# A change to a kernel

A Trainium2 kernel in raw Bass. Each change is traced through the code before it is run; then its result is given, and at the end why.

## The inputs

From the reference program:

~~~python
kernel_name = 'mk_seq_postln_d2_jaxref_r8_37ae21'
~~~

The reference program's inputs, by name, type and shape:

~~~text
L0_attn_x: float32 [4, 1024, 128]
L0_attn_t: float32 [512, 128]
L0_ffn_w_shared_in: float32 [128, 256]
L0_ffn_w_shared_out: float32 [128, 128]
L0_ffn_w1_shared: float32 [128, 256]
L0_ffn_w2: float32 [8, 128, 128]
L0_ffn_w_gate: float32 [128, 8]
L0_ffn_gate_bias: float32 [8]
L1_attn_phazor: float32 [128, 2]
L1_attn_phazor_init: float32 [128, 2]
L1_attn_last_conv_re: float32 [128]
L1_attn_last_conv_im: float32 [128]
L1_ffn_w_shared_in: float32 [128, 256]
L1_ffn_w_shared_out: float32 [128, 128]
L1_ffn_w1_shared: float32 [128, 256]
L1_ffn_w2: float32 [8, 128, 128]
L1_ffn_w_gate: float32 [128, 8]
L1_ffn_gate_bias: float32 [8]
~~~

## The kernel

This version passes the check below. Parts that the changes do not touch are left out, as marked.

~~~python
import itertools
import numpy as np
import concourse.bass as bass
from concourse import mybir
from contextlib import ExitStack
F32 = mybir.dt.float32
ALU = mybir.AluOpType
ACT = mybir.ActivationFunctionType
AX = mybir.AxisListType
ADD, SUB, MUL = ALU.add, ALU.subtract, ALU.mult
P = 128
BATCH, TIME = 4, 1024
TAPS = 512
CHUNKS = TIME // P
WIDE = BATCH * P
HALF = WIDE // 2
GROUP = 512
TILES = GROUP // P
EXPERTS = 8
HALF_EXPERTS = EXPERTS // 2
EPS = 1e-5
# ... lines 22 to 25 left out
ROOT_P = float(1.0 / np.sqrt(P))
GROUPS = 2 * BATCH
UNITS = 2 * GROUPS
ROUTES = 2 * BATCH
NT = 2 * TILES
LAST = UNITS - 1
PARTS = 2
PART_AT = [0, TILES - 1, TILES]
LOGITS = NT * EXPERTS
STRIP = 32
STRIPS = P // STRIP
STRIP_TOKENS = NT * P // STRIPS
DOUBLINGS = 10
# ... lines 39 to 69 left out
FWD_PARTS = [(0, 4), (4, 8), (8, LOADED)]
FWD_SLOT = {3: (0, 1, 1, 14), 1: (2, 3, 3, 15), 5: (4, 5, 5, 16), 2: (6, 17, 7, 18), 4: (8, 19, 9, 20), 0: (10, 11, 12, 13)}
INV_SLOT = {3: (0, 1, 14, 0), 1: (2, 3, 3, 15), 5: (4, 5, 5, 16), 2: (6, 7, 17, 18), 4: (8, 9, 19, 20), 0: (10, 11, 12, 13)}
def loaded(matrices, slots):
    m = np.zeros((P, LOADED, P), np.float32)
    for k, four in slots.items():
        for which, slot in enumerate(four):
# ... lines 77 to 79 left out
def in_parts(rows, parts):
    return np.concatenate([rows[:, lo:hi].reshape(-1) for lo, hi in parts])
def constants():
    return {
        "fwd": in_parts(loaded(forward_matrices(), FWD_SLOT), FWD_PARTS),
        "inv": loaded(inverse_matrices(), INV_SLOT),
        "ident": np.eye(P, dtype=np.float32),
# ... lines 87 to 93 stand in the diff
U_READY = {1: "v1", 5: "v5", 3: "v3", 2: "v20", 4: "v40", 0: "v41"}
ROUTES_OF = [(0, 1), (2,), (3,), (4,), (5,), (6,), (7,)]
ROUTE_OF = {batch: r for r, batches in enumerate(ROUTES_OF) for batch in batches}
# ... lines 97 to 99 left out
X_ORDER = [0, 2, 6, 4, 1, 5, 7, 3]
X_PARTS = [(0, 4), (4, 7), (7, 8)]
T_ORDER = [0, 1, 3, 2]
T_READY = {1: "V1", 5: "V5", 3: "V3", 2: "re2", 4: "re4", 0: "k6"}
# ... lines 104 to 113 stand in the diff
def ln1_piece(k):
    return k if k < 2 else k // 2 + 1
TURNS = [[(turn[0], int(turn[1])) for turn in turns] for turns in (
# ... lines 117 to 138 left out
def build(nc, d, out):
    ctx = ExitStack()
    with ctx:
        def sb(name, shape, dt=F32):
            return ctx.enter_context(nc.sbuf_tensor(name, shape, dt))
        def sem(name):
            return ctx.enter_context(nc.semaphore(name))
        xy = sb("xy", [P, 2, CHUNKS, HALF])
        def y_at(batch, first, count):
            return xy[:, batch // 2, first:first + count, batch % 2 * P:(batch % 2 + 1) * P]
        def y_chunk(batch, chunk):
            return xy[:, batch // 2, chunk, batch % 2 * P:(batch % 2 + 1) * P]
        def home(n, first=0, count=TILES):
            return y_at(n % GROUPS // 2, n % 2 * TILES + first, count)
# ... lines 153 to 156 left out
            return [ap[:, i * size:(i + 1) * size] for i in range(n)]
        def tile_at(half, at, other=None):
            area = (first, second)[half][:, 0:10240].rearrange("p (i c) -> p i c", c=HALF)
# ... lines 160 to 167 stand in the diff
        spec = [[[f[28 + 2 * k + i] for i in range(2)] for k in range(BLOCKS)] for f in flat]
        prod = [[second[:, 10240 + (2 * r + i) * GROUP:10240 + (2 * r + i + 1) * GROUP] for i in range(2)] for r in range(2)]
        fwd = third[:, 0:3072].rearrange("p (n c) -> p n c", c=P)
        inv = third[:, 3072:6144].rearrange("p (n c) -> p n c", c=P)
        filt = third[:, 6144:8704].rearrange("p (n c) -> p n c", c=P)
        t_in = filt[:, 0:4]
        t_w = filt[:, 4:8]
        t_u = filt[:, 8:20].rearrange("p (k i) c -> p k i c", k=BLOCKS)
        t_spec = sb("t_spec", [P, 4 + 3 * (BLOCKS - 1), P])
        wbc = [first[:, i * 4096:(i + 1) * 4096].rearrange("p (e c) -> p e c", e=EXPERTS) for i in range(2)]
# ... lines 178 to 182 left out
        zT = blocks(second[:, 11264:12288], 2, GROUP)
        hs_more = sb("hs_more", [P, 2 * GROUP])
        hs = (blocks(third[:, 0:3072], 6, GROUP) + blocks(third[:, 6144:8704], 5, GROUP) + blocks(hs_more[:], 2, GROUP)
# ... lines 186 to 192 stand in the diff
        w_gate = [sb(f"w_gate{l}", [P, STRIP]) for l in range(2)]
        bias = [sb(f"bias{l}", [P, 1]) for l in range(2)]
        logit_rows = sb("logit_rows", [P, STRIP_TOKENS])
        w_mean = [sb(f"w_mean{l}", [P, 1 + EXPERTS]) for l in range(2)]
        xT = [sb(f"xT{k}", [P, GROUP]) for k in range(GROUPS)]
        shifted, expo, key, pick = (sb(n, [P, 2 * NT, EXPERTS]) for n in ("shifted", "expo", "key", "pick"))
        gate = sb("gate", [P, 4, EXPERTS, TILES])
        gateT = [sb(f"gateT{i}", [4 * EXPERTS * TILES, P]) for i in range(2)]
        peak, total, rtotal, top, peak2, top2 = (sb(n, [P, 2 * NT]) for n in ("peak", "total", "rtotal", "top", "peak2", "top2"))
        junk = [xT[4 + e // 3][:, e % 3 * P:(e % 3 + 1) * P] for e in range(1 + EXPERTS)]
        ssq, ve, rs = ([sb(f"{n}{i}", [P, TILES]) for i in range(2)] for n in ("ssq", "ve", "rs"))
        nm3, ssq3, ve3, rs3, sh3 = ([sb(f"{n}{i}", [P, TILES]) for i in range(2)]
# ... lines 205 to 209 left out
        half_neg, half_pos = sb("half_neg", [P, NT]), sb("half_pos", [P, 1])
# ... lines 211 to 217 left out
        factor = [xT[GROUPS - 2][:], xT[GROUPS - 1][:]]
        def table_tmp(j):
            return xT[4][:, 0:1 << j], xT[5][:, 0:1 << j]
        ps = [ctx.enter_context(nc.psum_tensor(f"ps{i}", [P, GROUP], F32)) for i in range(8)]
        def block_bank(half, kind, i):
            return ps[BANKS[half][TURNS[half].index((kind, i))]]
        t_ps = [ps[4], ps[5]]
# ... lines 225 to 230 stand in the diff
        r_turned = [ps[2][:, 0:2 * P] if r == 1 else route_ps[:, 2 * P:4 * P] for r in range(ROUTES)]
        def r_logit(r):
            return r_turned[r].rearrange("p (h j s) -> p j h s", h=2, j=STRIPS)[:, :, :, 0:EXPERTS]
        r_key, r_rest = route_ps[:, 0:2 * LOGITS], route_ps[:, 2 * LOGITS:4 * LOGITS]
        r_gateT = route_ps[:, 4 * LOGITS:4 * LOGITS + P]
        gates = nc.dram_tensor("gates", (ROUTES, 2 * EXPERTS * TILES, P), F32).ap()
        x_loaded = [[sem(f"x_loaded{h}_{n}") for n in range(len(X_PARTS))] for h in range(2)]
        t_loaded, param_loaded = sem("t_loaded"), sem("param_loaded")
        fwd_loaded = [sem(f"fwd_loaded{i}") for i in range(3)]
        fwd_made, inv_made = sem("fwd_made"), sem("inv_made")
        inv_loaded, const_loaded = sem("inv_loaded"), sem("const_loaded")
        weights_loaded = [sem(f"weights_loaded{l}") for l in range(2)]
        set_up, padded, rows_set = sem("set_up"), sem("padded"), sem("rows_set")
        tab_sums, factored = sem("tab_sums"), sem("factored")
        dve_t, fwd_step = sem("dve_t"), [sem(f"fwd_step{h}") for h in range(2)]
        unity_made, sums_done, sums_kept = sem("unity_made"), sem("sums_done"), sem("sums_kept")
        t_block, x_block, t_kept = sem("t_block"), sem("x_block"), sem("t_kept")
        products, spectra, z_block, z_kept = sem("products"), sem("spectra"), sem("z_block"), sem("z_kept")
        dve_inv, pool_inv = [sem(f"dve_inv{h}") for h in range(2)], sem("pool_inv")
        inv_scaled = sem("inv_scaled")
        pool_col, pool_tab, act_tab = sem("pool_col"), sem("pool_tab"), sem("act_tab")
        dve_ln1, pool_ln1 = sem("dve_ln1"), sem("pool_ln1")
        normed1 = [sem(f"normed1_{k}") for k in range(GROUPS)]
        mean_found, centred = sem("mean_found"), sem("centred")
        ch_ready, ch_copied = sem("ch_ready"), sem("ch_copied")
        logits_done, logits_kept, logits_turned = sem("logits_done"), sem("logits_kept"), sem("logits_turned")
# ... lines 257 to 268 stand in the diff
        def load_x(engine, half, part):
# ... lines 270 to 276 stand in the diff
        def load_fwd(engine, part):
            lo, hi = FWD_PARTS[part]
            source = d["fwd"][P * P * lo:P * P * hi].rearrange("(p n c) -> p n c", p=P, c=P)
            engine.dma_start(fwd[:, lo:hi], source).then_inc(fwd_loaded[part], 16)
# ... lines 281 to 289 left out
        def _(sp):
            sp.dma_start(t_in, d["L0_attn_t"]).then_inc(t_loaded, 16)
# ... lines 292 to 299 left out
            sp.dma_start(ident[:], d["ident"]).then_inc(const_loaded, 16)
            sp.dma_start(rank[:], d["rank"]).then_inc(const_loaded, 16)
            for l in range(2):
                name = f"L{l}_ffn_"
                sp.dma_start(w_sin[l][:], d[name + "w_shared_in"]).then_inc(weights_loaded[l], 16)
                sp.dma_start(w_rin[l][:], d[name + "w1_shared"]).then_inc(weights_loaded[l], 16)
                sp.dma_start(w_out[l][:, 0], d[name + "w_shared_out"]).then_inc(weights_loaded[l], 16)
                sp.dma_start(w_out[l][:, 1:], d[name + "w2"].rearrange("e h c -> h e c")).then_inc(weights_loaded[l], 16)
                sp.wait_ge(padded, 4)
                sp.dma_start(w_gate[l][:, 0:EXPERTS], d[name + "w_gate"]).then_inc(weights_loaded[l], 16)
                for j in range(STRIPS):
                    sp.dma_start(bias[l][STRIP * j:STRIP * j + EXPERTS],
                                 d[name + "gate_bias"].rearrange("(p o) -> p o", o=1)).then_inc(weights_loaded[l], 16)
            def write_gates(r):
                sp.wait_ge(gate_copied, r + 1)
# ... lines 315 to 326 stand in the diff
                    sp.wait_ge(gate_written[ROUTE_OF[r] % 2], 16 * (ROUTE_OF[r] // 2 + 1))
                if n >= 2:
                    sp.wait_ge(scaled, EXPERTS * (n - 2) + HALF_EXPERTS)
                spread_part(n, r, g, 0)
                if n >= 2:
                    sp.wait_ge(scaled, EXPERTS * (n - 1))
                spread_part(n, r, g, 1)
            def store(n):
                sp.wait_ge(normed, n + 1)
                b, g = (n - GROUPS) // 2, n % 2
                sp.dma_start(out_dram[:, b, g], home(n)).then_inc(stored, 16)
# ... lines 338 to 341 left out
            for n in range(UNITS):
# ... lines 343 to 345 left out
                while spread < min(n + 4, written):
                    spread_gates(spread)
                    spread += 1
                if n - 1 >= GROUPS:
                    store(n - 1)
            sp.wait_ge(normed, LAST + 1)
            sp.dma_start(out_dram[:, BATCH - 1, 1, 0:PART_AT[1]], home(LAST, 0, PART_AT[1])).then_inc(stored, 16)
            sp.wait_ge(stored, 16 * (GROUPS - 1 + PARTS))
        @block.tensor
        def _(pe):
            mm = nc.tensor.matmul
            def filter_block(i):
                k = ORDER[i]
                pe.wait_ge(dve_t, after(T_DVE, T_READY[k]))
                if i >= 2:
                    pe.wait_ge(t_kept, 2 * (i - 1))
                for o in range(2):
                    for q in range(2):
                        if k == 0:
                            last_ = mm(t_ps[i % 2][:, (2 * o + q) * P:(2 * o + q + 1) * P], fwd[:, FWD_SLOT[0][2 * q + o], :],
                                       t_u[:, 0, q, :], start=True, stop=True)
                        else:
                            last_ = mm(t_ps[i % 2][:, o * P:(o + 1) * P], fwd[:, FWD_SLOT[k][2 * o + q], :], t_u[:, k, q, :],
                                       start=(q == 0), stop=(q == 1))
                last_.then_inc(t_block, 1)
# ... lines 371 to 383 left out
            def transform_block(half, kind, i, between=None, pieces=1):
                k, turn = ORDER[i], TURNS[half].index((kind, i))
                bank_free(half, turn)
                if kind == "f":
                    if half and k in SUMMED:
                        pe.wait_ge(sums_kept, SUMMED.index(k) + 1)
                    else:
                        pe.wait_ge(fwd_step[half], after(FWD1, "v01") if half and k == 0 else after(FWD, U_READY[k]))
                    matrices, slots, source, done = fwd, FWD_SLOT[k], u[half][k], x_block
                else:
                    if k:
                        pe.wait_ge(spectra, spectra_after(half, i))
                    else:
                        pe.wait_ge(products, 2 * (6 * half + i + 1))
                    matrices, slots, source, done = inv, INV_SLOT[k], spec[half][k], z_block
                for o in range(2):
                    target = block_bank(half, kind, i)[:, o * HALF:(o + 1) * HALF]
                    if k == 0 and kind == "f":
                        last_ = mm(target, matrices[:, slots[2 * o], :], source[o], start=True, stop=True)
                        continue
                    for piece, q in itertools.product(range(pieces), range(2)):
                        at = slice(piece * HALF // pieces, (piece + 1) * HALF // pieces)
                        rows = prod[i % 2][q][:, o * HALF:(o + 1) * HALF] if k == 0 else source[q]
                        last_ = mm(target[:, at], matrices[:, slots[2 * o + q], :], rows[:, at], start=(q == 0), stop=(q == 1))
                    if o == 0 and between:
                        between()
                last_.then_inc(done, 1)
# ... lines 411 to 418 stand in the diff
                last_.then_inc(sums_done, 1)
            def channels(norm, k):
                turn = CH_TURN[(norm, k)]
                if norm == 1:
                    pe.wait_ge(normed1[k], 1)
                elif norm == 2:
                    pe.wait_ge(normed, k + 1)
                else:
                    pe.wait_ge(normed3, k + 1)
                if turn:
                    pe.wait_ge(ch_copied, turn)
                for t in range(TILES):
                    last_ = nc.tensor.transpose(to_ch[:, t * P:(t + 1) * P], home(k, t, 1).rearrange("p t c -> p (t c)"), ident[:])
                last_.then_inc(ch_ready, 1)
            def tokens3(m):
# ... lines 434 to 436 left out
                for t in range(TILES):
                    last_ = nc.tensor.transpose(to_tok3[:, t * P:(t + 1) * P], zT[m % 2][:, t * P:(t + 1) * P], ident[:])
                last_.then_inc(z_ready, 1)
            def logits(r):
# ... lines 441 to 446 left out
                for j in range(STRIPS):
                    x = xT[2 * (r % BATCH) + j // 2]
                    last_ = mm(r_strips[STRIP * j:STRIP * (j + 1)], w_gate[l][:],
                               x[:, j % 2 * STRIP_TOKENS:(j % 2 + 1) * STRIP_TOKENS], start=True, stop=True)
                last_.then_inc(logits_done, 1)
            def turn_logits(r):
# ... lines 453 to 455 left out
                for h in range(2):
                    last_ = nc.tensor.transpose(r_turned[r][:, h * P:(h + 1) * P], logit_rows[:, h * P:(h + 1) * P], ident[:])
                last_.then_inc(logits_turned, 1)
            def turn_gates(r):
                rows = len(ROUTES_OF[r]) * NT * EXPERTS
# ... lines 461 to 463 left out
            def project(n, target, weights):
                pieces = TILES if n == 0 else 1
                for piece in range(pieces):
                    at = slice(piece * GROUP // pieces, (piece + 1) * GROUP // pieces)
                    last_ = mm(target[:, at], weights, xT[n % GROUPS][:, at], start=True, stop=True)
# ... lines 469 to 505 left out
            def tile_rows(target, n, t):
                l, at = n // GROUPS, slice(t * P, (t + 1) * P)
                mm(target[:, at], h_shared[n % 2][:, at], w_out[l][:, 0], start=True, stop=False)
                for e in range(EXPERTS):
                    if t == 0:
                        pe.wait_ge(scaled, EXPERTS * n + e + 1)
                    last_ = mm(target[:, at], hs[(EXPERTS * n + e) % 16][:, at], w_out[l][:, 1 + e], start=False,
                               stop=(e == EXPERTS - 1))
                return last_
            def experts(n, between):
# ... lines 516 to 524 left out
                for t in range(TILES):
                    last_ = tile_rows(y_ps[n % 2], n, t)
# ... lines 527 to 530 left out
            def last_experts():
# ... lines 532 to 534 left out
                for part in range(PARTS):
                    for t in range(PART_AT[part], PART_AT[part + 1]):
                        last_ = tile_rows(last_y[part], LAST, t)
                    last_.then_inc(y_ready, 1)
            def slot(n):
# ... lines 540 to 571 left out
                if n == LAST:
# ... lines 573 to 575 left out
            def keep_running(count):
                for _ in range(count):
                    mm(to_ch[:, 0:P], idle_rows, idle_rows, start=True, stop=True)
            pe.wait_ge(rows_set, 1)
            keep_running(14)
            pe.wait_ge(fwd_made, 1)
# ... lines 582 to 589 stand in the diff
            transform_block(0, "f", 2)
            pe.wait_ge(fwd_made, 6)
            filter_block(4)
            filter_block(5)
            transform_block(0, "f", 3)
            transform_block(0, "f", 4)
            transform_block(0, "f", 5)
            pe.wait_ge(inv_made, 4)
            transform_block(0, "i", 0, pieces=2)
            for i in range(1, BLOCKS):
                transform_block(0, "i", i)
            transform_block(1, "f", 0)
            transform_block(1, "f", 1)
# ... lines 603 to 614 stand in the diff
            def second_turns():
                channels(1, 2)
                logits(0)
                channels(1, 3)
            transform_block(1, "f", 4, second_turns)
            turn_logits(0)
            logits(1)
            transform_block(1, "i", 0, lambda: turn_logits(1))
            transform_block(1, "i", 1)
            transform_block(1, "i", 2)
            transform_block(1, "f", 5)
            transform_block(1, "i", 3, lambda: turn_gates(0))
# ... lines 627 to 635 left out
        def _(act):
# ... lines 637 to 669 left out
            def scale_differences():
                act.wait_ge(dve_inv[1], after(INV, "rm"))
                rows = tile_at(1, INV_AT["rm"], INV_AT["sm"])
# ... lines 673 to 688 left out
            def normalise1(k):
                b, g = k // 2, k % 2
                act.wait_ge(pool_ln1, (ln1_piece(k) + 1) * 2)
                for t in range(TILES):
                    chunk = g * TILES + t
                    last_ = run(y_chunk(b, chunk), y_chunk(b, chunk), ACT.Identity,
                                bias=sh1[:, b, chunk:chunk + 1], scale=rs1[:, b, chunk:chunk + 1])
                last_.then_inc(normed1[k], 1)
            def copy_channels(norm, k):
                turn = CH_TURN[(norm, k)]
                act.wait_ge(ch_ready, turn + 1)
                if norm == 2:
                    if k >= 4:
                        act.wait_ge(driven, 2 * (k - 3))
                    target = x2T[k % 4]
                else:
# ... lines 705 to 708 left out
                    target = xT[k][:]
# ... lines 710 to 720 left out
            def exponentials(r):
                count = len(ROUTES_OF[r])
                act.wait_ge(dve_gate, gate_steps(r) + 2 * count)
                run(expo[:, 0:count * NT], shifted[:, 0:count * NT], ACT.Exp).then_inc(exp_done, 1)
            def copy_gates(r):
# ... lines 726 to 728 left out
                rows = len(ROUTES_OF[r]) * NT * EXPERTS
                run(gateT[r % 2][0:rows], r_gateT[0:rows], ACT.Copy).then_inc(gate_copied, 1)
            def tile(n, t):
                return home(n, t, 1).rearrange("p t c -> p (t c)")
            def squares(n):
                act.wait_ge(summed, n + 1)
                if n >= 2:
                    act.wait_ge(pool_ve, n - 1)
                for t in range(TILES):
                    last_ = run(tile(n, t), y_ps[n % 2][:, t * P:(t + 1) * P], ACT.Square, scale=ROOT_P,
                                accum_out=ssq[n % 2][:, t:t + 1])
                last_.then_inc(squared, 1)
            def normalise(n):
                act.wait_ge(pool_rs, n + 1)
# ... lines 743 to 760 stand in the diff
                if m >= 2:
                    act.wait_ge(pool_rs3, 2 * (m - 1))
                for t in range(TILES):
                    run(tile(m, t), to_tok3[:, t * P:(t + 1) * P], ACT.Copy, scale=-1.0 / P,
                        accum_out=nm3[m % 2][:, t:t + 1]).then_inc(meant3, 1)
            def squares3(m):
                for t in range(TILES):
                    act.wait_ge(meant3, m * TILES + t + 1)
                    last_ = run(tile(m, t), to_tok3[:, t * P:(t + 1) * P], ACT.Square, bias=nm3[m % 2][:, t:t + 1],
                                accum_out=ssq3[m % 2][:, t:t + 1])
                last_.then_inc(squared3, 1)
            def normalise3(m):
                act.wait_ge(pool_rs3, 2 * (m + 1))
                for t in range(TILES):
                    last_ = run(tile(m, t), to_tok3[:, t * P:(t + 1) * P], ACT.Identity,
                                bias=sh3[m % 2][:, t:t + 1], scale=rs3[m % 2][:, t:t + 1])
                last_.then_inc(normed3, 1)
# ... lines 778 to 857 left out
            keep_filter(3)
            make_forward(2)
            keep_filter(4)
# ... lines 861 to 868 stand in the diff
            centre_weights(1)
            keep_sums(2)
            normalise1(0)
# ... lines 872 to 896 left out
            halve_sums()
            silu(1, 1)
            table_products(7)
# ... lines 900 to 910 stand in the diff
            tt, ts_ = nc.gpsimd.tensor_tensor, nc.gpsimd.tensor_scalar
            for l in range(2):
                nc.gpsimd.memset(w_gate[l][:], 0.0).then_inc(padded, 1)
                nc.gpsimd.memset(bias[l][:], 0.0).then_inc(padded, 1)
            nc.gpsimd.memset(half_neg[:], -0.5).then_inc(set_up, 1)
            nc.gpsimd.memset(eps[:], EPS).then_inc(set_up, 1)
            nc.gpsimd.memset(half_pos[:], 0.5).then_inc(set_up, 1)
            nc.gpsimd.memset(euler[:], float(np.e)).then_inc(set_up, 1)
# ... lines 919 to 944 left out
            def small_table(j):
                tmp = table_tmp(j)
                n, re, im = 1 << j, zr[:, j:j + 1], zi[:, j:j + 1]
                done = 2 + 4 * (DOUBLINGS - 1) + 6 * j
# ... lines 949 to 986 left out
                def at(name, other=None):
                    return tile_at(1, INV_AT[name], other and INV_AT[other])
# ... lines 989 to 1012 left out
            def scale_shift1(piece):
                b, first_, count = LN1_PIECES[piece]
                at = slice(first_, first_ + count)
                pool.wait_ge(dve_ln1, ln1_steps(piece + 1))
                tt(rs1[:, b, at], ve1[:, b, at], half_neg[:, 0:count], ALU.pow).then_inc(pool_ln1, 1)
                pool.wait_ge(pool_ln1, piece * 2 + 1)
                tt(sh1[:, b, at], nm1[:, b, at], rs1[:, b, at], MUL).then_inc(pool_ln1, 1)
            def root(n):
                pool.wait_ge(squared, n + 1)
                tt(ve[n % 2][:], ssq[n % 2][:], eps[:, 0:TILES], ADD).then_inc(pool_ve, 1)
                pool.wait_ge(pool_ve, n + 1)
# ... lines 1024 to 1037 stand in the diff
                pool.wait_ge(pool_ve3, m + 1)
                if m >= 2:
                    pool.wait_ge(normed3, m - 1)
                tt(rs3[m % 2][:], ve3[m % 2][:], half_neg[:, 0:TILES], ALU.pow).then_inc(pool_rs3, 1)
                pool.wait_ge(pool_rs3, 2 * m + 1)
                tt(sh3[m % 2][:], nm3[m % 2][:], rs3[m % 2][:], MUL).then_inc(pool_rs3, 1)
            def drive_state(m):
                lo, hi = m % 2 * GROUP, (m % 2 + 1) * GROUP
# ... lines 1046 to 1050 left out
                tt(drive[0][m % 2], x2T[m % 4], in_re[:, lo:hi], MUL).then_inc(driven, 1)
                tt(drive[1][m % 2], x2T[m % 4], in_im[:, lo:hi], MUL).then_inc(driven, 1)
            def turn_state(m):
                lo, hi = m % 2 * GROUP, (m % 2 + 1) * GROUP
# ... lines 1055 to 1107 left out
            inverse_sums(3)
            table_sums(8)
            inverse_sums(4)
# ... lines 1111 to 1118 stand in the diff
            def filter_sums(piece):
                t = t_in
                A, C, Em, Ep = (t_w[:, i, :] for i in range(4))
                U = t_u
                t0, t1, t2, t3 = (t[:, T_ORDER.index(n), :] for n in range(4))
                if piece == 0:
                    dve.wait_ge(t_loaded, 16)
                    ts_(t0[0:1, :], t0[0:1, :], 1.0, None, ADD).then_inc(dve_t, 1)
                    dve.wait_ge(dve_t, after(T_DVE, "delta"))
                    tt(U[:, 3, 0, :], t0, t2, SUB).then_inc(dve_t, 1)
                    tt(U[:, 3, 1, :], t1, t3, SUB).then_inc(dve_t, 1)
                if piece == 1:
                    stt(A, t2, 0.5, t0, MUL, ADD).then_inc(dve_t, 1)
                    stt(C, t1, 0.5, t3, MUL, ADD).then_inc(dve_t, 1)
                    dve.wait_ge(dve_t, after(T_DVE, "C"))
                    stt(U[:, 1], t[:, 1:4:2], ROOT, t_w[:, 0:2], MUL, ADD).then_inc(dve_t, 1)
                    stt(U[:, 5], t[:, 1:4:2], -ROOT, t_w[:, 0:2], MUL, ADD).then_inc(dve_t, 1)
                if piece == 2:
                    tt(filt[:, 6:18:11], t[:, 0:2], t[:, 2:4], SUB).then_inc(dve_t, 1)
                    tt(filt[:, 7:14:6], t[:, 0:2], t[:, 2:4], ADD).then_inc(dve_t, 1)
                    dve.wait_ge(dve_t, after(T_DVE, "Ep"))
                    stt(U[:, 2, 0, :], U[:, 4, 1, :], 0.5, Em, MUL, ADD).then_inc(dve_t, 1)
                    stt(U[:, 4, 0, :], U[:, 2, 1, :], -0.5, Ep, MUL, ADD).then_inc(dve_t, 1)
                    tt(U[:, 0, 0, :], Ep, U[:, 2, 1, :], ADD).then_inc(dve_t, 1)
                    tt(U[:, 0, 1, :], Em, U[:, 4, 1, :], SUB).then_inc(dve_t, 1)
            def forward_transform(half, piece):
                step = fwd_step[half]
                x = {n: xy[:, half, i] for i, n in enumerate(X_ORDER)}
                def have(part):
                    dve.wait_ge(x_loaded[half][part], 16)
# ... lines 1149 to 1155 stand in the diff
                    return tile.unsqueeze(1).to_broadcast([P, 2, HALF])
                low, high = xy[:, half, 0:2], xy[:, half, 2:4]
                if piece == 0:
                    have(0)
                    tt(at("d06", "d24"), low, high, SUB).then_inc(step, 1)
                    tt(at("E", "D"), low, high, ADD).then_inc(step, 1)
                    have(1)
                    tt(at("s15"), x[1], x[5], ADD).then_inc(step, 1)
                    tt(at("d15"), x[1], x[5], SUB).then_inc(step, 1)
                    own("d15")
                    tt(at("H", "B"), at("s15", "d15"), twice(x[7]), SUB).then_inc(step, 1)
                    have(2)
                    own("H")
                    tt(rows(3, 0, (3, 1)), at("d06", "H"), at("d24", "x3"), SUB).then_inc(step, 1)
                if piece == 1:
                    stt(at("A", "C"), at("d24", "H"), 0.5, at("d06", "x3"), MUL, ADD).then_inc(step, 1)
# ... lines 1172 to 1181 stand in the diff
                    tt(rows(0, 1), at("Em"), at("Ep"), SUB).then_inc(step, 1)
                if piece == 2 and not half:
                    tt(at("F", "G"), at("s15", "d15"), twice(x[7]), ADD).then_inc(step, 1)
                    own("F")
                    tt(at("Fm", "Em"), at("F", "E"), at("D", "x3"), SUB).then_inc(step, 1)
                    tt(at("Fp", "Ep"), at("F", "E"), at("D", "x3"), ADD).then_inc(step, 1)
                if piece == 3:
                    own("Fp")
                    tt(rows(0, 0, (2, 1)), at("Ep", "G"), at("Fp", "d24"), ADD).then_inc(step, 1)
                    stt(rows(2), at("Fm"), 0.5, at("Em"), MUL, ADD).then_inc(step, 1)
                    tt(rows(0, 1, (4, 1)), at("Em", "G"), at("Fm", "d24"), SUB).then_inc(step, 1)
                    stt(rows(4), at("Fp"), -0.5, at("Ep"), MUL, ADD).then_inc(step, 1)
# ... lines 1194 to 1212 left out
                def at(name, other=None):
                    return tile_at(half, INV_AT[name], other and INV_AT[other])
# ... lines 1215 to 1255 left out
            def moments1(piece):
                b, first_, count = LN1_PIECES[piece]
                at, here = slice(first_, first_ + count), slice(b * NT + first_, b * NT + first_ + count)
                stats, sums = stats1[:, here], sums1[:, here]
                done = ln1_steps(piece)
# ... lines 1261 to 1278 left out
            def normalise_rows(k):
                b, g = k // 2, k % 2
                dve.wait_ge(pool_ln1, (ln1_piece(k) + 1) * 2)
                for t in range(TILES):
                    chunk = g * TILES + t
                    last_ = ts_(y_chunk(b, chunk), y_chunk(b, chunk), rs1[:, b, chunk:chunk + 1],
# ... lines 1285 to 1288 left out
            def route_first(r):
                batches = ROUTES_OF[r]
                done, count = gate_steps(r), len(batches) * NT
# ... lines 1292 to 1308 left out
                first_ = 2 * len(batches)
# ... lines 1310 to 1315 left out
            def route_second(r):
                batches = ROUTES_OF[r]
                done, count = gate_steps(r) + 2 * (len(batches) - 1), len(batches) * NT
# ... lines 1319 to 1350 left out
                tt(gate[:, 0:groups].rearrange("p g e t -> p g t e"), key_.rearrange("p (g t) e -> p g t e", t=TILES),
                   over_experts(all_(rtotal)).rearrange("p (g t) e -> p g t e", t=TILES), MUL).then_inc(dve_gate, 1)
            def hidden(n, kind):
                dve.wait_ge(up_done, 2 * n + kind + 1)
                dve.wait_ge(silu_done, 2 * n + kind + 1)
                if kind == 0:
                    target, up = h_shared[n % 2], shared_ps[:]
                else:
                    target = up = routed_ps(n)[:]
                tt(target, up, sil[kind], MUL).then_inc(h_done, 1)
            def scale_rows(n, between):
                dve.wait_ge(h_done, 2 * n + 2)
                rows = routed_ps(n)
                if n == 1:
# ... lines 1365 to 1372 stand in the diff
            def tiles(ap):
                return ap.rearrange("p (t c) -> p t c", c=P)
# ... lines 1375 to 1385 stand in the diff
            def scan(m):
                lo, hi = m % 2 * GROUP, (m % 2 + 1) * GROUP
                dve.wait_ge(pool_col, 13)
                for part in range(2):
# ... lines 1390 to 1394 left out
                    start = state[part][:, lo - 1:lo] if m % 2 else col[:, 10 + part:11 + part]
                    nc.vector.tensor_tensor_scan(state[part][:, lo:hi], col[:, 6:7].to_broadcast([P, GROUP]),
# ... lines 1397 to 1455 left out
            scale_rows(0, {})
            hidden(1, 0)
            hidden(1, 1)
# ... lines 1459 to 1466 stand in the diff
PARAMS = ["L1_attn_phazor", "L1_attn_phazor_init", "L1_attn_last_conv_re", "L1_attn_last_conv_im"]
def laid_out(name, value):
    if name == "L0_attn_x":
        x = value.reshape(2, 2, CHUNKS, P, P).transpose(3, 0, 2, 1, 4)[:, :, X_ORDER]
        x = x.reshape(P, 2, CHUNKS, HALF)
        return np.concatenate([in_parts(x[:, half], X_PARTS) for half in range(2)])
# ... lines 1473 to 1489 left out
~~~

## The check

Each version is built for the chip and then run in the instruction-level simulator with its race detector on. The run must end, and the outputs must be finite and agree with the reference within bounds. A version can fail by a data race, a semaphore race, a deadlock, NaN or inf, wrong values, a read of memory that it has not written, or a refusal by the build. The simulator fills memory that was never written with NaN and refuses most reads of bytes that still belong to an earlier tile. The race detector takes semaphore waits and drains, with what follows from them, as order. Queue order serves between TensorE's matmuls and transposes, except in the row-tile case below; on another engine it does not order a compute instruction's write after an earlier compute instruction's read, whatever the distance. It also counts as data races, when nothing orders them, two engines on one PSUM bank and 32-partition quadrant, reads included; two matmuls from different row tiles of one tiling mode into one bank and quadrant; and two Pool instructions in which different Q7 cores both read or both write the same 16 partitions, the cores being counted from each operand's start partition. A wait on an engine's compute instruction covers its earlier compute instructions. Most reads of SBUF or PSUM bytes last written under another tensor's name are refused, padding included.

## Change 1, to the kernel above

~~~diff
--- before.py
+++ after.py
@@ -87,7 +87,7 @@
         "rank": np.tile(np.arange(EXPERTS, 0, -1, dtype=np.float32), (P, 1, 1)),
     }
 FWD = ["d06", "E", "s15", "d15", "H", "v3", "A", "v1", "v5", "F", "Fm", "Fp", "v21", "v20", "v41", "v40"]
-FWD1 = [*FWD[:FWD.index("v5") + 1], "F", "low", "high", "v00", "v01"]
+FWD1 = [*FWD[:FWD.index("v5") + 1], "F", "S", "low", "high", "v00", "v01"]
 T_DVE = ["delta", "re3", "V3", "A", "C", "V1", "V5", "Em", "Ep", "re2", "re4", "k0", "k6"]
 INV = ["a", "rm", "aR", "g", "p", "m", "um", "e", "o", "ep", "f", "y0", "s", "qr", "qm", "y1", "y4", "y5", "y7"]
 INV_SUMS = INV[INV.index("um") + 1:]
@@ -104,10 +104,7 @@
 def after(steps, name):
     return steps.index(name) + 1
 SUMMED = [2, 4]
-ROW_SUMS = {
-    2: ((("E", 1.0), ("s15", 0.5), ("x7", 0.5), ("D", -0.5), ("x3", -1.0)), (("d15", 1.0), ("x7", 1.0), ("d24", 1.0))),
-    4: ((("E", 1.0), ("x3", 1.0), ("s15", -0.5), ("x7", -0.5), ("D", -0.5)), (("d15", 1.0), ("x7", 1.0), ("d24", -1.0))),
-}
+ROW_SUMS = {2: ((("S", 1.0), ("T", -1.0)), (("G", 1.0), ("d24", 1.0))), 4: ((("S", 1.0), ("T", 1.0)), (("G", 1.0), ("d24", -1.0)))}
 LN1_PIECES = [(0, 0, TILES), (0, TILES, TILES), (1, 0, NT), (2, 0, NT), (3, 0, NT)]
 def ln1_steps(piece):
     return sum(count + 6 for _, _, count in LN1_PIECES[:piece])
@@ -160,8 +157,9 @@
             return area[:, at] if other is None else area[:, at:other + 1:other - at]
         flat = [blocks(a[:, 0:10240], 40, HALF) for a in (first, second)]
         u = [[[f[2 * k + i] for i in range(2)] for k in range(BLOCKS)] for f in flat]
-        FWD_AT = {name: 12 + i for i, name in enumerate((
-            "Fm", "Em", "Fp", "Ep", "s15", "d15", "d06", "d24", "H", "B", "F", "G", "E", "D", "A", "C", "x3"))}
+        FWD_AT = [{name: 12 + i for i, name in enumerate(names)} for names in (
+            ("Fm", "Em", "Fp", "Ep", "s15", "d15", "d06", "d24", "H", "B", "F", "G", "E", "D", "A", "C", "x3"),
+            ("S", "Em", "T", "Ep", "s15", "d15", "d06", "d24", "H", "B", "E", "D", "F", "G", "A", "C", "x3"))]
         INV_AT = {name: at for at, name in zip([*range(12, 28), *range(30, 40)], (
             "p", "uu", "m", "f", "q", "g", "r", "v", "a", "cc", "rm", "sm", "s", "qm", "gv", "qr",
             "aR", "t2", "w", "ep", "t1", "e", "o", "um", "ph", "mh"))}
@@ -186,7 +184,7 @@
               + [second[:, 7168:7680]] + blocks(second[:, 10240:11264], 2, GROUP))
         ident = sb("ident", [P, P])
         rank = sb("rank", [P, 1, EXPERTS])
-        UNITY = {1.0: ident[:], -1.0: filt[:, 0], 0.5: filt[:, 1], -0.5: filt[:, 2]}
+        UNITY = {1.0: ident[:], -1.0: filt[:, 0]}
         w_sin = [sb(f"w_sin{l}", [P, 2 * P]) for l in range(2)]
         w_rin = [sb(f"w_rin{l}", [P, 2 * P]) for l in range(2)]
         w_out = [sb(f"w_out{l}", [P, 1 + EXPERTS, P]) for l in range(2)]
@@ -225,6 +223,7 @@
         gate_ps, shared_ps, y_ps, to_tok3, to_ch, route_ps = ps[0], ps[1], [ps[3], ps[4]], ps[5], ps[6], ps[7]
         idle_rows = xT[GROUPS - 1][:, 0:P]
         last_y = [ps[4], ps[5]]
+        last_sum, last_square = xT[0][:, 0:P + 1], xT[1][:, 0:P + 1]
         def routed_ps(n):
             return to_tok3 if n == 1 else ps[2]
         r_strips = route_ps[:, 0:STRIP_TOKENS]
@@ -257,12 +256,14 @@
         dve_gate, exp_done = sem("dve_gate"), sem("exp_done")
         gate_turned, gate_copied = sem("gate_turned"), sem("gate_copied")
         gate_written = [sem(f"gate_written{i}") for i in range(2)]
+        first_spread = [sem(f"first_spread{pair}") for pair in range(EXPERTS // 2)]
         spread_done = [[sem(f"spread_done{i}_{part}") for part in range(2)] for i in range(2)]
         gate_done, up_done, silu_done, h_done = (sem(n) for n in ("gate_done", "up_done", "silu_done", "h_done"))
         scaled, y_ready, summed = sem("scaled"), sem("y_ready"), sem("summed")
         squared, pool_ve, pool_rs, normed = sem("squared"), sem("pool_ve"), sem("pool_rs"), sem("normed")
         driven, scanned, turned, subbed = sem("driven"), sem("scanned"), sem("turned"), sem("subbed")
         z_ready, z_added = sem("z_ready"), sem("z_added")
+        last_squared, last_normed = sem("last_squared"), sem("last_normed")
         meant3, squared3, pool_ve3, pool_rs3, normed3 = sem("meant3"), sem("squared3"), sem("pool_ve3"), sem("pool_rs3"), sem("normed3")
         stored = sem("stored")
         out_dram = out.rearrange("b (g n p) c -> p b g n c", p=P, g=2)
@@ -270,7 +271,7 @@
             lo, hi = X_PARTS[part]
             target = xy[:, half, lo:hi].rearrange("p n c -> p (n c)")
             if part == 2:
-                target = tile_at(half, FWD_AT["x3"])
+                target = tile_at(half, FWD_AT[half]["x3"])
             first_ = P * HALF * (half * CHUNKS + lo)
             source = d["L0_attn_x"][first_:first_ + P * HALF * (hi - lo)].rearrange("(p c) -> p c", p=P)
             engine.dma_start(target, source).then_inc(x_loaded[half][part], 16)
@@ -315,12 +316,17 @@
                 batches = ROUTES_OF[r]
                 target = gates[batches[0]:batches[-1] + 1].rearrange("r a c -> (r a) c")
                 sp.dma_start(target, gateT[r % 2][0:len(batches) * NT * EXPERTS]).then_inc(gate_written[r % 2], 16)
+            def spread_rows(n, r, g, first_, count, done):
+                first_row = (g * EXPERTS + first_) * TILES
+                rows = gates[r, first_row:first_row + count * TILES].rearrange("a c -> (a c)")
+                target = wbc[n % 2][:, first_:first_ + count]
+                sp.dma_start(target.rearrange("p e c -> p (e c)"), rows.partition_broadcast(P)).then_inc(done, 16)
             def spread_part(n, r, g, part):
-                first_row = (2 * g + part) * HALF_EXPERTS * TILES
-                rows = gates[r, first_row:first_row + HALF_EXPERTS * TILES].rearrange("a c -> (a c)")
-                target = wbc[n % 2][:, part * HALF_EXPERTS:(part + 1) * HALF_EXPERTS]
-                sp.dma_start(target.rearrange("p e c -> p (e c)"), rows.partition_broadcast(P)).then_inc(
-                    spread_done[n % 2][part], 16)
+                if n == 0:
+                    for pair in (2 * part, 2 * part + 1):
+                        spread_rows(n, r, g, 2 * pair, 2, first_spread[pair])
+                    return
+                spread_rows(n, r, g, part * HALF_EXPERTS, HALF_EXPERTS, spread_done[n % 2][part])
             def spread_gates(n):
                 r, g = n // 2, n % 2
                 if g == 0:
@@ -411,8 +417,7 @@
             def add_rows(k, between=None):
                 for o, terms in enumerate(ROW_SUMS[k]):
                     for n, (name, factor_) in enumerate(terms):
-                        rows = xy[:, 1, X_ORDER.index(7)] if name == "x7" else tile_at(1, FWD_AT[name])
-                        last_ = mm(ps[SUMMED.index(k)][:, o * HALF:(o + 1) * HALF], UNITY[factor_], rows,
+                        last_ = mm(ps[SUMMED.index(k)][:, o * HALF:(o + 1) * HALF], UNITY[factor_], tile_at(1, FWD_AT[1][name]),
                                    start=(n == 0), stop=(n == len(terms) - 1))
                         if o == 1 and n == 0 and between:
                             between()
@@ -582,8 +587,9 @@
             filter_block(0)
             filter_block(1)
             keep_running(6)
+            pe.wait_ge(fwd_made, 2)
+            filter_block(2)
             pe.wait_ge(fwd_made, 4)
-            filter_block(2)
             filter_block(3)
             transform_block(0, "f", 0)
             transform_block(0, "f", 1)
@@ -603,12 +609,12 @@
             transform_block(1, "f", 2)
             pe.wait_ge(const_loaded, 16 * 2)
             pe.wait_ge(weights_loaded[0], 16 * (5 + STRIPS))
-            pe.wait_ge(unity_made, 3)
+            pe.wait_ge(unity_made, 1)
             pe.wait_ge(z_kept, 12)
-            pe.wait_ge(fwd_step[1], after(FWD, "A"))
+            pe.wait_ge(fwd_step[1], after(FWD1, "S"))
             add_rows(2)
-            add_rows(4, lambda: channels(1, 0))
-            transform_block(1, "f", 3)
+            add_rows(4)
+            transform_block(1, "f", 3, lambda: channels(1, 0))
             shared_gate(0)
             channels(1, 1)
             shared_up(0)
@@ -743,18 +749,17 @@
                 for t in range(TILES):
                     last_ = run(tile(n, t), y_ps[n % 2][:, t * P:(t + 1) * P], ACT.Copy, scale=rs[n % 2][:, t:t + 1])
                 last_.then_inc(normed, 1)
-            def last_squares(part):
-                act.wait_ge(summed, LAST + part + 1)
-                if part == 0:
-                    act.wait_ge(pool_ve, LAST - 1)
-                for t in range(PART_AT[part], PART_AT[part + 1]):
-                    last_ = run(tile(LAST, t), last_y[part][:, t * P:(t + 1) * P], ACT.Square, scale=ROOT_P,
+            def last_squares():
+                act.wait_ge(summed, LAST + 2)
+                act.wait_ge(pool_ve, LAST - 1)
+                for t in range(PART_AT[1]):
+                    last_ = run(tile(LAST, t), last_y[0][:, t * P:(t + 1) * P], ACT.Square, scale=ROOT_P,
                                 accum_out=ssq[LAST % 2][:, t:t + 1])
                 last_.then_inc(squared, 1)
-            def last_normalise(part):
-                act.wait_ge(pool_rs, LAST + part + 1)
-                for t in range(PART_AT[part], PART_AT[part + 1]):
-                    last_ = run(tile(LAST, t), last_y[part][:, t * P:(t + 1) * P], ACT.Copy, scale=rs[LAST % 2][:, t:t + 1])
+            def last_normalise():
+                act.wait_ge(pool_rs, LAST + 1)
+                for t in range(PART_AT[1]):
+                    last_ = run(tile(LAST, t), last_y[0][:, t * P:(t + 1) * P], ACT.Copy, scale=rs[LAST % 2][:, t:t + 1])
                 last_.then_inc(normed, 1)
             def means3(m):
                 act.wait_ge(z_added, m + 1)
@@ -861,8 +866,7 @@
             keep_filter(5)
             make_inverse()
             act.wait_ge(const_loaded, 16 * 2)
-            for scale in (-1.0, 0.5, -0.5):
-                run(UNITY[scale], ident[:], ACT.Copy, scale=scale).then_inc(unity_made, 1)
+            run(UNITY[-1.0], ident[:], ACT.Copy, scale=-1.0).then_inc(unity_made, 1)
             centre_weights(0)
             for i in range(BLOCKS):
                 keep_inverse(0, i)
@@ -900,11 +904,9 @@
             table_products(8)
             for n in range(UNITS):
                 slot(n)
-            for part in range(PARTS):
-                last_squares(part)
-            for part in range(PARTS):
-                last_normalise(part)
-            act.wait_ge(normed, LAST + PARTS)
+            last_squares()
+            last_normalise()
+            act.wait_ge(last_normed, 1)
             act.dma_start(out_dram[:, BATCH - 1, 1, PART_AT[1]:TILES], home(LAST, PART_AT[1], TILES - PART_AT[1])).then_inc(stored, 16)
         @block.gpsimd
         def _(pool):
@@ -1024,14 +1026,16 @@
                 if n >= 2:
                     pool.wait_ge(normed, n - 1)
                 tt(rs[n % 2][:], ve[n % 2][:], half_neg[:, 0:TILES], ALU.pow).then_inc(pool_rs, 1)
-            def last_root(part):
-                at = slice(PART_AT[part], PART_AT[part + 1])
-                pool.wait_ge(squared, LAST + part + 1)
+            def last_roots():
+                at = slice(0, PART_AT[1])
+                pool.wait_ge(squared, LAST + 1)
                 tt(ve[LAST % 2][:, at], ssq[LAST % 2][:, at], eps[:, at], ADD).then_inc(pool_ve, 1)
-                pool.wait_ge(pool_ve, LAST + part + 1)
-                if part == 0:
-                    pool.wait_ge(normed, LAST - 1)
+                pool.wait_ge(pool_ve, LAST + 1)
+                pool.wait_ge(normed, LAST - 1)
                 tt(rs[LAST % 2][:, at], ve[LAST % 2][:, at], half_neg[:, at], ALU.pow).then_inc(pool_rs, 1)
+                at = slice(PART_AT[1], TILES)
+                pool.wait_ge(last_squared, 1)
+                tt(rs[LAST % 2][:, at], ssq[LAST % 2][:, at], half_neg[:, at], ALU.pow).then_inc(pool_rs, 1)
             def root3(m):
                 pool.wait_ge(squared3, m + 1)
                 ts_(ve3[m % 2][:], ssq3[m % 2][:], 1.0 / P, EPS, MUL, ADD).then_inc(pool_ve3, 1)
@@ -1111,8 +1115,7 @@
             first_state()
             for n in range(UNITS):
                 slot(n)
-            for part in range(PARTS):
-                last_root(part)
+            last_roots()
         @block.vector
         def _(dve):
             tt, ts_, stt = nc.vector.tensor_tensor, nc.vector.tensor_scalar, nc.vector.scalar_tensor_tensor
@@ -1149,7 +1152,7 @@
                 def own(name):
                     dve.wait_ge(step, after(FWD, name))
                 def at(name, other=None):
-                    return tile_at(half, FWD_AT[name], other and FWD_AT[other])
+                    return tile_at(half, FWD_AT[half][name], other and FWD_AT[half][other])
                 def rows(k, i=0, other=None):
                     return tile_at(half, 2 * k + i, other and 2 * other[0] + other[1])
                 def twice(tile):
@@ -1172,10 +1175,12 @@
                     own("A")
                     stt(rows(1, 0, (1, 1)), at("B", "D"), ROOT, at("A", "C"), MUL, ADD).then_inc(step, 1)
                     stt(rows(5, 0, (5, 1)), at("B", "D"), -ROOT, at("A", "C"), MUL, ADD).then_inc(step, 1)
+                if piece == 1 and half:
+                    tt(at("F", "G"), at("s15", "d15"), twice(x[7]), ADD).then_inc(step, 1)
+                    dve.wait_ge(step, after(FWD1, "F"))
+                    stt(at("S", "T"), at("D", "F"), -0.5, at("E", "x3"), MUL, ADD).then_inc(step, 1)
                 if piece == 2 and half:
-                    tt(at("F"), at("s15"), x[7], ADD).then_inc(step, 1)
                     tt(at("Em"), at("E"), at("D"), ADD).then_inc(step, 1)
-                    dve.wait_ge(step, after(FWD1, "F"))
                     tt(at("Ep"), at("F"), at("x3"), ADD).then_inc(step, 1)
                     dve.wait_ge(step, after(FWD1, "high"))
                     tt(rows(0), at("Em"), at("Ep"), ADD).then_inc(step, 1)
@@ -1365,8 +1370,10 @@
                     dve.wait_ge(spectra, spectra_after(1, BLOCKS - 2))
                     dve.wait_ge(z_kept, 24)
                 for e in range(EXPERTS):
-                    if e % HALF_EXPERTS == 0:
-                        dve.wait_ge(spread_done[n % 2][e // HALF_EXPERTS], 16 * (n // 2 + 1))
+                    if n == 0 and e % 2 == 0:
+                        dve.wait_ge(first_spread[e // 2], 16)
+                    if n and e % HALF_EXPERTS == 0:
+                        dve.wait_ge(spread_done[n % 2][e // HALF_EXPERTS], 16 * (n // 2 + n % 2))
                     tt(hs[(EXPERTS * n + e) % 16], rows[:], wbc[n % 2][:, e], MUL).then_inc(scaled, 1)
                     if e in between:
                         between[e]()
@@ -1375,11 +1382,23 @@
             def add_input(n):
                 dve.wait_ge(y_ready, n + 1)
                 tt(tiles(y_ps[n % 2][:]), tiles(y_ps[n % 2][:]), home(n), ADD).then_inc(summed, 1)
-            def last_input(part):
-                lo, hi = PART_AT[part], PART_AT[part + 1]
-                y = tiles(last_y[part][:])[:, lo:hi]
-                dve.wait_ge(y_ready, LAST + part + 1)
-                tt(y, y, home(LAST, lo, hi - lo), ADD).then_inc(summed, 1)
+            def last_tile(t):
+                return home(LAST, t, 1).rearrange("p t c -> p (t c)")
+            def last_inputs():
+                y = tiles(last_y[0][:])[:, 0:PART_AT[1]]
+                nc.vector.memset(last_sum[:, P:P + 1], float(np.sqrt(P * EPS))).then_inc(summed, 1)
+                dve.wait_ge(y_ready, LAST + 1)
+                tt(y, y, home(LAST, 0, PART_AT[1]), ADD).then_inc(summed, 1)
+                t = PART_AT[1]
+                dve.wait_ge(y_ready, LAST + PARTS)
+                tt(last_sum[:, 0:P], last_y[1][:, t * P:(t + 1) * P], last_tile(t), ADD).then_inc(summed, 1)
+                dve.wait_ge(summed, LAST + 3)
+                dve.wait_ge(pool_ve, LAST - 1)
+                stt(last_square, last_sum, 1.0 / P, last_sum, MUL, MUL, accum_out=ssq[LAST % 2][:, t:t + 1]).then_inc(last_squared, 1)
+            def last_rows():
+                t = PART_AT[1]
+                dve.wait_ge(pool_rs, LAST + 2)
+                ts_(last_tile(t), last_sum[:, 0:P], rs[LAST % 2][:, t:t + 1], None, MUL).then_inc(last_normed, 1)
             def add_tokens(m):
                 dve.wait_ge(z_ready, m + 1)
                 tt(tiles(to_tok3[:]), tiles(to_tok3[:]), home(m), ADD).then_inc(z_added, 1)
@@ -1459,8 +1478,8 @@
             scale_rows(1, {})
             for n in range(UNITS):
                 slot(n)
-            for part in range(PARTS):
-                last_input(part)
+            last_inputs()
+            last_rows()
 INPUTS = ["L0_attn_x", "L0_attn_t", "L0_ffn_w_shared_in", "L0_ffn_w_shared_out", "L0_ffn_w1_shared", "L0_ffn_w2",
           "L0_ffn_w_gate", "L0_ffn_gate_bias", "L1_ffn_w_shared_in", "L1_ffn_w_shared_out", "L1_ffn_w1_shared", "L1_ffn_w2",
           "L1_ffn_w_gate", "L1_ffn_gate_bias"]
~~~

### Trace

1. The diff, in order.
- `FWD1` gains "S" after "F".
- `ROW_SUMS` now has two terms per row, over S, T, G and d24.
- `FWD_AT` becomes one dict per half.
- `UNITY` drops its ±0.5 entries.
- `last_sum` and `last_square` are views of `xT[0]` and `xT[1]`, 129 columns each.
- Six semaphores are new: four `first_spread`, `last_squared`, `last_normed`.
- The x3 load and `at` index `FWD_AT[half]`.
- Unit 0's spread is split into four pair DMAs.
- `add_rows` reads only tiles.
- `filter_block(2)` waits for `fwd_made` 2 instead of 4.
- The PE waits become `unity_made` 1 and "S". `channels(1, 0)` moves into forward block 3.
- ACT, Pool and DVE tails: the last tile of unit 15 moves to DVE.
- Half 1, piece 1 computes F/G and S/T, and the waits of `scale_rows` change.

2. Half 1 step counts. Piece 0 issues d06, E, s15, d15, H, v3: 1 to 6. Piece 1 issues A 7, v1 8, v5 9, F/G 10, S/T 11. Piece 2 issues Em 12, Ep 13, v00 14, v01 15. `FWD1` gives F 10, S 11, high 13, v01 15. Every wait lands on its instruction. S/T waits for 10, which covers D, E, F. Ep reads F, whose wait now sits in piece 1, ahead of it on the same queue. The counts close.

3. Does the new layout break a pair slice? Half 1: S12, Em13, T14, Ep15, s15 16, d15 17, d06 18, d24 19, H20, B21, E22, D23, F24, G25, A26, C27, x3 28. `at("E","x3")` is 22:29:6, giving 22 and 28. `at("D","F")` is 23, 24. `at("S","T")` is 12, 14. `at("d24","x3")` is 19:29:9, giving 19 and 28. `at("d06","x3")` is 18:29:10, giving 18 and 28. `at("d24","H")` is 19, 20 and `at("B","D")` is 21, 23. All ascend and name the right blocks. The x3 DMA writes block 28, the block that is read. x7 is chunk 6, in part 1, which `have(1)` awaited in piece 0.

4. Arithmetic. S = E − 0.5D and T = x3 − 0.5(s15 + x7). S − T is E + 0.5 s15 + 0.5 x7 − 0.5D − x3, the old row 2. S + T is the old row 4. G ± d24 is d15 + x7 ± d24, as before. Equal values.

5. PE reads. `add_rows` uses S 12, T 14, G 25, d24 19 after `fwd_step[1]` ≥ 11, which covers all four. `UNITY[-1.0]` is `filt[:, 0]`, written by the single remaining ACT copy, and `unity_made` 1 is that copy. Do half 1's inverse tiles ("p" at 12, "m" at 14) overwrite S and T early? Their inputs come from half 1 inverse matmuls, issued after `add_rows` in the PE stream. The Trainium skill's TensorE page says matmuls start and complete in program order, so that dependence covers the reads.

6. `filter_block(2)` at `fwd_made` 2. The waits 1, 4, 6 match groups: slots 14 and 15 in one instruction, then three for part 1, then two for part 2. Blocks 0 and 1 run after 1. If `ORDER` begins 3, 1, 5, block 2 needs slots 4, 5 and 16; block 3 needs 17 and 18, consistent with 4. `make_forward` and `ORDER` are left out. That slot 16 is part 1's first product is not printed; nothing printed contradicts it. This remains a residual.

7. `channels(1, 0)` inside `transform_block(1, "f", 3, ...)`. In a forward block `between` fires only if k is not 0. Blocks 0 to 2 of half 1 precede `add_rows`, so k = 2, 4, 0 fall in 3 to 5; block 4 already carries `second_turns`, so k = 0 is not there. With `FWD_SLOT`'s key order, block 3 is k = 2. It waits for `sums_kept` 1, and ACT runs `keep_sums(2)` before `normalise1(0)`, so no cycle arises on the printed lines. `to_ch` is `ps[6]`; half 1's forward block 4 already interleaves with it. `CH_TURN[(1,0)]` and `bank_free` are left out. The consumer `shared_gate(0)` still follows the channels.

8. Spread of unit 0. Pair p copies rows from 2p·4, eight rows of 128, into two experts of 512 columns: 1024 elements on both sides. DVE waits at e = 0, 2, 4, 6 for its pair's 16. For n = 1 the target is 16·(0+1); n = 2: 16·1, as unit 0 no longer adds; n = 3: 32; n = 14: 112, n = 15: 128. Each matches the DMA count on its semaphore. The unit 2 rewrite of `wbc[0]` waits for `scaled` 4 and 8, and those DVE reads had waited for all pairs.

9. Tail counts, LAST = 15. `summed` is 15 after unit 14; the memset makes 16, the three-tile add 17, the last add 18. ACT waits for 17, so it starts after the add into `ps[4]`. The square waits for 18, covering the memset of column 128 and columns 0 to 127. Both are views of `xT[0]`, the same name. Old readers of `xT[0]` and `xT[1]` are unit 8 and 9 projections and second-layer logits; DVE has passed `up_done` for unit 15 through `hidden`, later on PE.

10. PSUM. The last add reads `ps[5]`, columns 384 to 511, after `y_ready` 17, when PE is finished. ACT meanwhile reads `ps[4]`; the banks differ. The first add, after 16, touches `ps[4]` while PE writes `ps[5]`.

11. Values. The accumulator sums x²/128 over 128 columns plus (sqrt(128·EPS))²/128 = EPS. Pool raises it to −0.5 without a separate epsilon, equal to before. `ssq[1]` column 3 is written after `pool_ve` 14, which is root 13's read of `ssq[1]`. ACT writes columns 0 to 2 only.

12. Pool and output. `pool_rs` is 15 before; the two powers make 16 and 17. ACT waits for 16, DVE for 17. `rs[1]` column 3 was last read by ACT's `normalise(13)`, covered by `normed` 14. DVE writes `home(15)` tile 3 after `pool_rs` 17, which follows `last_squared`, which follows `summed` 18, so its own earlier read is ordered. ACT's DMA waits for `last_normed` 1; SP's waits for `normed` 16, the single last normalise. `stored` still totals 9 DMAs.

13. Weighing. No printed line gives a fault. The riskiest new access is the DVE square over `last_sum`, closed by `dve.wait_ge(summed, LAST + 3)`, with `last_squared` ordering its accumulator for Pool. The early `filter_block(2)` and the moved `channels(1, 0)` rest partly on unseen lines but fit the printed counts. The forecast is a pass.

Verdict before the run: it passes the check (chance of passing: 85 in 100).

### Result

The version passed the check. It also gave the right result on a Trainium2 chip.

## Why change 1 passed

A near version failed with a data race:

~~~text
PsumBankConflict: PSUM bank conflict (core 0): Activation READ(ps4) and the earlier DVE READ(ps4) both use PSUM bank 4, partitions 0-31, and nothing orders them: the earlier instruction is DVE instruction #479 and engine Activation is only synchronized with DVE instructions through #476.
[cut]
~~~

From that version to this one:

~~~diff
--- before.py
+++ after.py
@@ -356,5 +356,4 @@
                     store(n - 1)
             sp.wait_ge(normed, LAST + 1)
-            sp.wait_ge(last_normed, 1)
             sp.dma_start(out_dram[:, BATCH - 1, 1, 0:PART_AT[1]], home(LAST, 0, PART_AT[1])).then_inc(stored, 16)
             sp.wait_ge(stored, 16 * (GROUPS - 1 + PARTS))
@@ -760,5 +759,5 @@
             def last_normalise():
                 act.wait_ge(pool_rs, LAST + 1)
-                for t in range(PART_AT[1] - 1):
+                for t in range(PART_AT[1]):
                     last_ = run(tile(LAST, t), last_y[0][:, t * P:(t + 1) * P], ACT.Copy, scale=rs[LAST % 2][:, t:t + 1])
                 last_.then_inc(normed, 1)
@@ -908,5 +907,5 @@
             last_squares()
             last_normalise()
-            act.wait_ge(last_normed, 2)
+            act.wait_ge(last_normed, 1)
             act.dma_start(out_dram[:, BATCH - 1, 1, PART_AT[1]:TILES], home(LAST, PART_AT[1], TILES - PART_AT[1])).then_inc(stored, 16)
         @block.gpsimd
@@ -1399,6 +1398,4 @@
             def last_rows():
                 t = PART_AT[1]
-                dve.wait_ge(pool_rs, LAST + 1)
-                ts_(last_tile(t - 1), last_y[0][:, (t - 1) * P:t * P], rs[LAST % 2][:, t - 1:t], None, MUL).then_inc(last_normed, 1)
                 dve.wait_ge(pool_rs, LAST + 2)
                 ts_(last_tile(t), last_sum[:, 0:P], rs[LAST % 2][:, t:t + 1], None, MUL).then_inc(last_normed, 1)
~~~

The easiest place to break is bank `ps[4]` in the tail. ACT reads it in `last_squares` and `last_normalise`, while DVE still has the last tile to finish.

`act.wait_ge(summed, LAST + 2)` is a wait for 17. It puts ACT after the DVE add that reads and writes `ps[4]`. From then on DVE stays out of that bank. The last add reads `last_y[1]`, which is `ps[5]`. The square and `ts_(last_tile(t), last_sum[:, 0:P], ...)` use SBUF.

The near version left tile 2 to DVE, as `ts_(last_tile(t - 1), last_y[0][:, (t - 1) * P:t * P], ...)`, while ACT normalised tiles 0 and 1 from the same bank. DVE's `pool_rs` wait of 16 orders it after ACT's squares, but nothing orders it against ACT's Copy reads. The message names the DVE read as #479 and ACT's knowledge as ending at #476. The printed order fits: #476 is likely the three-tile add, then the last add, the square and this read. Giving all three tiles to ACT removes the pair.

The rule is one PSUM bank and 32-partition quadrant between two engines, reads included. The check, the message and the Trainium skill's PSUM page agree on it.

The trace in hindsight. The forecast was right. Step 10 decided it: the last DVE add uses `ps[5]` while ACT reads `ps[4]`. Steps 9 and 12 supply the waits, `summed` 17 and 18 and `pool_rs` 16 and 17. Step 10 does not spell out that the square and `last_rows` read `last_sum` rather than PSUM, though step 13 names the square's operand.



Step 6 guessed how `fwd_made` increments group the slots and supposed that `ORDER` begins 3, 1, 5, and step 7 took `ORDER` from the keys of `FWD_SLOT`. Step 7 also lacked `CH_TURN` and `bank_free`. The pass settles that the early `filter_block(2)` and the moved `channels(1, 0)` meet no fault in the check. The chip run separately gave right values. The left-out lines themselves remain unprinted.

To carry over. When a tail's work is split between ACT and DVE, list every PSUM bank each engine still touches after their last common wait. Two reads of different columns in one bank and quadrant already conflict.
